# A change to a kernel

A Trainium2 kernel in Tile. Each change is traced through the code before it is run; then its result is given, and at the end why.

## The inputs

From the reference program:

~~~python
kernel_name = 'mk_adaln_ffn_d1_seqx_r4_1ecc4f'
~~~

The reference program's inputs, by name, type and shape:

~~~text
x: float32 [8, 256, 1024]
itok_B_2_6: int32 [8]
L0_cond_W_gate: float32 [2752, 1024]
L0_cond_W_up: float32 [2752, 1024]
L0_cond_W_down: float32 [1024, 2752]
L0_cond_A_gate: float32 [1, 16, 16, 1024]
L0_cond_B_gate: float32 [1, 16, 2752, 16]
L0_cond_A_up: float32 [1, 16, 16, 1024]
L0_cond_B_up: float32 [1, 16, 2752, 16]
L0_cond_A_down: float32 [1, 16, 16, 2752]
L0_cond_B_down: float32 [1, 16, 1024, 16]
L0_ffn_W_gate: float32 [1024, 8]
L0_ffn_b_gate: float32 [8]
L0_ffn_W_e: float32 [8, 1024, 1024]
L0_ffn_b_e: float32 [8, 1024]
~~~

## The kernel

This version passes the check below. Parts that the changes do not touch are left out, as marked.

~~~python
from contextlib import ExitStack
import concourse.bass as bass
import concourse.tile as tile
from concourse import mybir
from concourse.masks import make_identity
from concourse._compat import with_exitstack
F32 = mybir.dt.float32
I32 = mybir.dt.int32
BF16 = mybir.dt.bfloat16
F16 = mybir.dt.float16
AF = mybir.ActivationFunctionType
ALU = mybir.AluOpType
AX = mybir.AxisListType
P = 128
PSUM = bass.MemoryType.PSUM
B, S, H, F = 8, 256, 1024, 2752
R, RANK = 16, 16
E, TOP_K = 8, 2
T = B * S
KC = H // P
TH = T // 2
NB = 512
NTH = TH // P
FC = F // P
TAIL = FC
TW = F - FC * P
GROUPS = [[FC - 1, TAIL]] + [list(range(c, c + 4)) for c in range(0, FC - 1, 4)]
GW = [sum(TW if c == TAIL else P for c in g) for g in GROUPS]
C_OFF, C_MASK = 0, 2
C_TAIL = C_MASK + 2
C_TRI = C_TAIL + 4
C_IOTA = C_TRI + E * E
C_TOK = C_IOTA + P
C_BASE = C_TOK + T // P
C_END = C_BASE + E
C_THR = C_END + E
C_ROW = C_THR + T // P
C_SPARE = C_ROW + 1
NJ = 5
NPOS = E * NJ
C_ALL = C_SPARE + NPOS + 1
SPARE = (NJ + 1) * P
ROOM = NJ * P
NOV = max((TOP_K * T - k * ROOM) // P + k for k in range(TOP_K, TOP_K * T // ROOM + 1))
WB = KC // 2 * NB
FAR = 1 << 13
HALF = P // 2
@with_exitstack
def tile_lora_glu_then_moe(ctx: ExitStack, tc: tile.TileContext, a: dict, out: bass.AP):
    nc = tc.nc
    const = ctx.enter_context(tc.tile_pool(name="const", bufs=1))
    dramp = ctx.enter_context(tc.tile_pool(name="rows", bufs=1, space=bass.MemoryType.DRAM))
    xp = ctx.enter_context(tc.tile_pool(name="x", bufs=1))
    c0 = ctx.enter_context(ExitStack())
    wp = c0.enter_context(tc.tile_pool(name="w", bufs=2))
    up = c0.enter_context(tc.tile_pool(name="u", bufs=2))
    lp = c0.enter_context(tc.tile_pool(name="lora", bufs=1))
    lp2 = c0.enter_context(tc.tile_pool(name="lora2", bufs=1))
    actp = c0.enter_context(tc.tile_pool(name="act", bufs=2))
    condp = c0.enter_context(tc.tile_pool(name="cond", bufs=1))
    psp = ctx.enter_context(tc.tile_pool(name="ps", bufs=8, space=PSUM))
    def psum(name):
        return psp.tile([P, NB], F32, tag="ps", name=name)
    add, sub = ALU.add, ALU.subtract
    def vop(dst, x, y, op):
        nc.vector.tensor_tensor(dst, x, y, op)
    def pop(dst, x, y, op):
        nc.gpsimd.tensor_tensor(dst, x, y, op)
    xt = {}
    def load_x(h, eng, blocks):
        for kh, q in blocks:
            xt[h, kh, q] = xp.tile([P, KC // 2, NB], F32, tag=f"x{kh}{q}", name=f"x{h}_{kh}{q}")
            eng.dma_start(
                xt[h, kh, q].rearrange("p k t -> p (k t)"), a["xq"][h * 4 + kh * 2 + q]
            )
    def sums_x(h):
        t1, t2, t3 = (
            xp.tile([P, KC // 2, NB], F32, tag=f"xt{i}", name=f"xt{h}_{i}") for i in (1, 2, 3)
        )
        b11, b12, b21, b22 = (xt[h, kh, q] for kh, q in ((0, 0), (0, 1), (1, 0), (1, 1)))
        vop(t1, b12, b11, sub)
        vop(t2, b22, t1, sub)
        vop(t3, b22, b12, sub)
        xt[h, "ops"] = (b11, b21, b22, t1, t2, t3)
        return b12, b21, t2
    def last_sum_x(h, s):
        b12, b21, t2 = s
        vop(b12, b21, t2, sub)
        xt[h, "ops"] += (b12,)
    gu_w, d_w = {}, {}
    def sums_w(kind, raw, n, name):
        a11, a12, a22, a21 = (raw[:, i, :n] for i in range(4))
        s2, s3, s4 = (
            wp.tile([P, 2 * P if kind == "d" else NB], F32, tag=f"{kind}s{i}", name=f"{name}_s{i}", bufs=1)[:, :n]
            for i in (2, 3, 4)
        )
        pop(s3, a11, a21, sub)
        pop(a21, a21, a22, add)
        pop(s2, a21, a11, sub)
        pop(s4, a12, s2, sub)
        return a11, a12, a22, a21, s2, s3, s4
    def load_gu(h, c):
        raw = wp.tile([P, 4, NB], F32, tag="gu", name=f"wgu{h}_{c}")
        if c == TAIL:
            nc.sync.dma_start(
                raw.rearrange("p i n -> p (i n)")[:, : KC * P], a["W_tail"]
            )
            gu_w[h, c] = raw
            return
        nc.sync.dma_start(raw.rearrange("p i n -> p (i n)"), a["W_gu"][c])
        gu_w[h, c] = sums_w("gu", raw, NB, f"wgu{h}_{c}")
    def load_d(h, g, i):
        n = len(GROUPS[g]) // 2 * P
        raw = wp.tile([P, 4, 2 * P], F32, tag="d", name=f"wd{h}_{g}_{i}")
        nc.sync.dma_start(
            raw.rearrange("p i n -> p (i n)")[:, : 4 * n], a[f"W_d{g}"][i]
        )
        raw = raw.rearrange("p i n -> p (i n)")[:, : 4 * n].rearrange("p (i n) -> p i n", n=n)
        d_w[h, g, i] = sums_w("d", raw, n, f"wd{h}_{g}_{i}")
    idx = const.tile([P, 2], I32, name="idx")
    nc.scalar.dma_start(idx, a["idx"])
    ctab = const.tile([P, C_ALL], F32, name="ctab")
# ... lines 123 to 126 left out
    utri = const.tile([P, P], BF16, name="utri")
    nc.scalar.dma_start(utri, a["utri"])
    comb = const.tile([P, P], F32, name="comb")
    nc.scalar.dma_start(comb, a["comb"])
    wgate = const.tile([P, KC * E + 32 - E], F32, name="wgate")
    nc.scalar.dma_start(wgate, a["W_router"])
    bgate = const.tile([P, E], F32, name="bgate")
    nc.scalar.dma_start(bgate, a["b_router"].partition_broadcast(P))
    ident = const.tile([P, P], F32, name="ident")
    make_identity(nc, ident)
    ones = const.tile([P, P], BF16, name="ones")
    nc.vector.memset(ones, 1.0)
    cond_rows = dramp.tile([T, H], F32, name="cond_rows")
    idf = const.tile([P, 2], F32, name="idf")
    wrap = const.tile([P, 2], F32, name="wrap")
# ... lines 142 to 145 left out
    rowf = const.tile([P, 2, 2], F32, name="rowf")
    rowi = const.tile([P, 2, 2], I32, name="rowi")
# ... lines 148 to 153 left out
    def gather(dst, table, row):
        return nc.gpsimd.indirect_dma_start(
            out=dst,
            out_offset=None,
            in_=table,
            in_offset=bass.IndirectOffsetOnAxis(ap=row, axis=0),
        )
    def masked(dst, src):
        nc.vector.tensor_tensor(
            dst.rearrange("p (b s) -> p b s", s=S),
            src.rearrange("p (b s) -> p b s", s=S),
            ctab[:, C_MASK : C_MASK + 2].unsqueeze(2).to_broadcast([P, 2, S]),
            ALU.mult,
        )
    lora = {}
    def load_lora_gu(h):
        lora[h, "raw"] = lp.tile([P, H], F32, tag="raw", name=f"raw_gu{h}")
        gather(lora[h, "raw"], a["A_gu"], rows["gu", h])
    def load_lora_d(h):
        lora[h, "bd"] = lp2.tile([P, H], F32, tag="bd", name=f"bd{h}")
        gather(lora[h, "bd"], a["B_d"], rows["d", h])
    def load_lora_group(h, g):
        w = GW[g]
        t = lp.tile([P, NB], F32, tag="bgu", name=f"bgu{h}_{g}", bufs=2)[:, :w]
        gather(t, a[f"B_gu{g}"], rows["gu", h])
        lora[h, "bgu", g] = t
        t = lp.tile([P, NB], F32, tag="ad", name=f"ad{h}_{g}")[:, :w]
        gather(t, a[f"A_d{g}"], rows["d", h])
        lora[h, "ad", g] = t
    def lora_aT(h):
        raw = lora[h, "raw"]
        aT = lora[h, "aT"] = lp.tile([P, KC, P], F32, tag="aT", name=f"aT{h}")
        for k0 in range(0, KC, 4):
            ps = psum(f"ps_aT{h}_{k0}")
            for k in range(4):
                nc.tensor.transpose(
                    ps[:, k * P : (k + 1) * P], raw[:, (k0 + k) * P : (k0 + k + 1) * P], ident
                )
            nc.scalar.copy(aT[:, k0 : k0 + 4, :].rearrange("p k r -> p (k r)"), ps)
    def lora_t(h):
# ... lines 194 to 205 left out
        lora[h, "t"] = lp.tile([P, NB], F32, tag="t", name=f"t{h}")
        masked(lora[h, "t"], ps)
    def lora_rows(banks, w, t):
        for q in range(4):
            strip = slice(32 * q, 32 * q + 32)
            nc.tensor.matmul(
                banks[q],
                w[q][strip, :],
                t[strip, :],
                start=False,
                stop=True,
                skip_group_check=True,
            )
    def products(name, A, X, n, between=None):
        def prod(label, ai, xi, bank=None, stop=True):
            ps = psum(f"ps_{name}{label}") if bank is None else bank
            for j in range(n):
                nc.tensor.matmul(
                    ps,
                    A(ai, j),
                    X(xi, j),
                    start=(j == 0 and bank is None),
                    stop=(j == n - 1 and stop),
                    skip_group_check=True,
                )
            return ps
        p1 = prod("1", 0, 0, stop=False)
        u2 = up.tile([P, NB], F32, tag="u2", name=f"u2_{name}")
        nc.scalar.copy(u2, p1)
        p5 = prod("5", 3, 3, stop=False)
        if between is not None:
            between()
        p6 = prod("6", 4, 4)
        vop(u2, p6, u2, add)
        p7 = prod("7", 5, 5)
        u3 = up.tile([P, NB], F32, tag="u3", name=f"u3_{name}")
        vop(u3, p7, u2, add)
        vop(u2, p5, u2, add)
        prod("2", 1, 1, bank=p1, stop=False)
        p4 = prod("4", 2, 6, stop=False)
        p3 = prod("3", 6, 2, stop=False)
        return p1, p3, p4, p5, u3, u2
    acts = {}
    def act_tile(h, c, q):
        acts[h, c, q] = actp.tile([P, NB], F32, tag=f"a{q}", name=f"a{h}_{c}_{q}", bufs=6)
        return acts[h, c, q]
    def gate(sg, g):
        nc.scalar.activation(sg, g, AF.Sigmoid)
        vop(sg, g, sg, ALU.mult)
    def gate_up(h, g, c, between=None):
        bgu = lora[h, "bgu", g]
        at = GROUPS[g].index(c) * P
        t = lora[h, "t"] if (h, "t") in lora else None
        if c == TAIL:
            return gate_up_tail(h, g, bgu[:, at : at + TW])
        A, X = gu_w.pop((h, c)), xt[h, "ops"]
        X = lambda i, j: xt[h, "ops"][i][:, j, :]
        p1, p3, p4, p5, u3, u4 = products(
            f"gu{h}_{c}", lambda i, j: A[i][:, j * P : (j + 1) * P], X, KC // 2, between
        )
        lora_rows((p1, p3, p4, p5), [bgu[:, at : at + P]] * 4, lora[h, "t"])
        for q, (lo, hi) in enumerate((((None, p1), (p4, u3)), ((p3, u4), (p5, u3)))):
            sg = up.tile([P, NB], F32, tag=f"sg{q}", name=f"sg{h}_{c}_{q}")
            if q == 0:
                gate(sg, p1)
                c21 = up.tile([P, NB], F32, tag="c21", name=f"c21_{h}_{c}", bufs=1)
                vop(c21, p4, u3, add)
                vop(act_tile(h, c, q), c21, sg, ALU.mult)
            else:
                vop(u4, p3, u4, add)
                vop(u3, p5, u3, add)
                gate(sg, u4)
                vop(act_tile(h, c, q), u3, sg, ALU.mult)
    def gate_up_tail(h, g, bgu):
        w = gu_w.pop((h, TAIL)).rearrange("p i n -> p (i n)")
        for q in range(2):
            b = lp2.tile([P, 2, TW], F32, tag="btail", name=f"btail{h}_{q}")
            for m in range(2):
                col = C_TAIL + 2 * m + q
                nc.vector.tensor_scalar(b[:, m, :], bgu, ctab[:, col : col + 1], None, ALU.mult)
            ps = psum(f"ps_tail{h}_{q}")
            for k in range(KC):
# ... lines 288 to 297 left out
            sg = up.tile([P, NB], F32, tag=f"sg{q}", name=f"sgt{h}_{q}")
            gate(sg[:TW], ps[:TW])
            u = up.tile([P, NB], F32, tag="u3", name=f"ut{h}_{q}")
            nc.scalar.copy(u[:TW], ps[TW:])
            t = act_tile(h, TAIL, q)
            nc.gpsimd.memset(t[TW:], 0.0)
            vop(t[:TW], u[:TW], sg[:TW], ALU.mult)
    sums_a = {}
    def act_sums(h, g, j):
        n = len(GROUPS[g]) // 2
        ca, cb = GROUPS[g][j], GROUPS[g][j + n]
        b11, b12, b21, b22 = acts[h, ca, 0], acts[h, ca, 1], acts[h, cb, 0], acts[h, cb, 1]
        t1, t2, t3, t4 = (
            actp.tile([P, NB], F32, tag=f"at{i}", name=f"at{h}_{g}_{j}_{i}") for i in range(4)
        )
        vop(t1, b12, b11, sub)
        vop(t2, b22, t1, sub)
        vop(t3, b22, b12, sub)
        vop(t4, b21, t2, sub)
        sums_a[h, g, j] = (b11, b21, b22, t1, t2, t3, t4)
    def lora_adT(h, g):
        raw, chunks = lora[h, "ad", g], GROUPS[g]
        aT = lora[h, "adT", g] = lp2.tile([P, 4, 64], F32, tag="adT", name=f"adT{h}_{g}")
        ps = psum(f"ps_adT{h}_{g}").rearrange("p (j r) -> p j r", r=P)
        full = len(chunks) - (chunks[-1] == TAIL)
        for j, c in enumerate(chunks):
            w = TW if c == TAIL else P
            nc.tensor.transpose(ps[:w, j, :], raw[:, j * P : j * P + w], ident)
        nc.scalar.copy(aT[:, :full, :], ps[:, :full, :64])
        if full < len(chunks):
            nc.gpsimd.memset(aT[TW:, full, :], 0.0)
            nc.scalar.copy(aT[:TW, full, :], ps[:TW, full, :64])
    def lora_td(h, g):
# ... lines 331 to 343 left out
        if g == 0:
            lora[h, "td"] = lp.tile([P, NB], F32, tag="td", name=f"td{h}")
            nc.vector.tensor_copy(lora[h, "td"], ps)
        else:
            vop(lora[h, "td"], ps, lora[h, "td"], add)
    def lora_td_all(h):
        ps = psum(f"ps_tds{h}")
        nc.tensor.matmul(ps, comb, lora[h, "td"], start=True, stop=True)
        masked(lora[h, "td"], ps)
    cond = {}
    def down(h, g, i, between=None):
        n, last = len(GROUPS[g]) // 2, g == len(GROUPS) - 1
        A = d_w.pop((h, g, i))
        p1, p3, p4, p5, u3, u4 = products(
            f"d{h}_{g}_{i}",
            lambda ai, j: A[ai][:, j * P : (j + 1) * P],
            lambda xi, j: sums_a[h, g, j][xi],
            n,
            between,
        )
        if g == 0:
            for o in range(2):
                for q in range(2):
                    cond[h, 2 * i + o, q] = condp.tile(
                        [P, NB], F32, tag=f"cond{2 * i + o}_{q}", name=f"cond{h}_{2 * i + o}_{q}"
                    )
        d11, d12, d21, d22 = (cond[h, 2 * i + o, q] for o in range(2) for q in range(2))
        if last:
            bd, td = lora[h, "bd"], lora[h, "td"]
            lo, hi = (bd[:, (2 * i + o) * P : (2 * i + o + 1) * P] for o in range(2))
            lora_rows((p1, p3, p4, p5), (lo, lo, hi, hi), td)
        if g == 0:
            nc.scalar.copy(d11, p1)
            vop(d12, p3, u4, add)
            vop(d21, p4, u3, add)
            vop(d22, p5, u3, add)
            return
        vop(d11, p1, d11, add)
        for d, u in ((d12, u4), (d21, u3), (d22, u3)):
            pop(d, d, u, add)
        for d, ps in ((d12, p3), (d21, p4), (d22, p5)):
            vop(d, ps, d, add)
    sel = const.tile([P, 2, NTH, E], BF16, name="sel")
    def router_part(h, i):
        ps = psum(f"ps_route{h}_{i}")
        for q in range(4):
            c = 2 * i + q // 2
            nc.tensor.matmul(
                ps[32 * q : 32 * q + 32, :], wgate[:, c * E : c * E + 32], cond[h, c, q % 2], start=True, stop=True
            )
        if i == 0:
            lora[h, "lgT"] = up.tile([P, NB], F32, tag="c21", name=f"lgT{h}", bufs=1)
            nc.vector.tensor_copy(lora[h, "lgT"], ps)
        else:
            vop(lora[h, "lgT"], ps, lora[h, "lgT"], add)
    def router(h):
        ps = psum(f"ps_logit{h}")
        for c in range(4):
            nc.tensor.transpose(
                ps[:, c * P : (c + 1) * P], lora[h, "lgT"][:, c * P : (c + 1) * P], ident
            )
        parts = ps.rearrange("p (c m q e) -> p q c m e", m=2, q=2, e=32)
        lg = const.tile([P, 2, 4, E], F32, tag="lg", name=f"lg{h}")
        nc.vector.tensor_tensor(
            lg,
            parts[:, :, :, 0, :E],
            bgate.unsqueeze(1).unsqueeze(1).to_broadcast([P, 2, 4, E]),
            add,
        )
        nc.vector.tensor_tensor(lg, parts[:, :, :, 1, :E], lg, add)
        lg = lg.rearrange("p q c e -> p (q c) e")
        full = [P, NTH, E, E]
        own = lg.unsqueeze(3).to_broadcast(full)
        other = lg.unsqueeze(2).to_broadcast(full)
        beats, ties = (
            up.tile([P, NB], F32, tag=tag, name=f"{tag}cmp{h}").rearrange(
                "p (t e j) -> p t e j", e=E, j=E
            )
            for tag in ("u2", "u3")
        )
        tri = ctab[:, C_TRI:C_IOTA].rearrange("p (e j) -> p e j", j=E)
        nc.vector.tensor_tensor(beats, other, own, ALU.is_gt)
        nc.vector.tensor_tensor(ties, other, own, ALU.is_equal)
        nc.vector.tensor_tensor(ties, ties, tri.unsqueeze(1).to_broadcast(full), ALU.mult)
        nc.vector.tensor_tensor(beats, beats, ties, ALU.add)
        rank = const.tile([P, NTH, E], F32, tag="rank", name=f"rank{h}")
        nc.vector.tensor_reduce(rank, beats, AX.X, ALU.add)
        nc.vector.tensor_scalar(sel[:, h], rank, float(TOP_K), 1.0, ALU.is_lt, ALU.mult)
    cnt = const.tile([P, 2, E], F32, name="cnt")
    base1 = const.tile([P, E], F32, name="base1")
    NK = TOP_K * NTH
    def behind(ins, others):
        for o in others:
            tc.add_manual_dep(
                ins.ins,
                o.ins.name,
                mybir.DependencyInfo(mybir.DependencyClass.NoSync, mybir.DependencyReason.DATA),
                reason="this goes first",
            )
    def small(shape, name, dt=F32, tag=None):
        return const.tile(shape, dt, tag=tag or name, name=name)
    def lower_higher(pos):
        slot = small([P, TOP_K, NTH], "slot")
        both = small([P, NTH], "both")
        nc.vector.tensor_reduce(slot[:, 1, :], pos, AX.X, ALU.max)
        nc.vector.tensor_reduce(both, pos, AX.X, ALU.add)
        vop(slot[:, 0, :], both, slot[:, 1, :], sub)
        return slot.rearrange("p k t -> p (k t)")
    def tokens(h, slot, n, tile_tags, lanes, pool=up):
        def onehot(tag, name):
            return pool.tile([P, 2 * NB], F16, tag=tag, name=name, bufs=2)
        tilei = small([P, NK], "tilei", I32)
        tilef = small([P, NK], "tilef")
        lane = small([P, NK], "lane")
        nc.vector.tensor_copy(tilei, slot)
        nc.vector.tensor_scalar(tilei, tilei, 7, None, ALU.arith_shift_right)
        nc.vector.tensor_copy(tilef, tilei)
        nc.vector.scalar_tensor_tensor(lane, tilef, -float(P), slot, ALU.mult, add)
        tile1, tok1 = (
            onehot(tag, f"{nm}{h}_{n}")[:, : NK * n].rearrange("p (k t) -> p k t", t=n)
            for nm, tag in zip(("tile1", "tok1"), tile_tags)
        )
        iota = ctab[:, C_IOTA : C_IOTA + P]
        nc.vector.tensor_tensor(
            tile1,
            tilef.unsqueeze(2).to_broadcast([P, NK, n]),
            iota[:, :n].unsqueeze(1).to_broadcast([P, NK, n]),
            ALU.is_equal,
        )
        number = ctab[:, C_TOK + h * NTH : C_TOK + (h + 1) * NTH]
        pop(
            tok1.rearrange("p (k t) n -> p k t n", k=TOP_K),
            tile1.rearrange("p (k t) n -> p k t n", k=TOP_K),
            number.unsqueeze(1).unsqueeze(3).to_broadcast([P, TOP_K, NTH, n]),
            ALU.mult,
        )
        lane1 = {}
        for c in range(0, NK, 8):
            lane1[c] = onehot(lanes[c // 8], f"lane{h}_{n}_{c}").rearrange(
                "p (k t) -> p k t", t=P
            )
            nc.vector.tensor_tensor(
                lane1[c],
                lane[:, c : c + 8].unsqueeze(2).to_broadcast([P, 8, P]),
                iota.unsqueeze(1).to_broadcast([P, 8, P]),
                ALU.is_equal,
            )
        def product(first=()):
            bank = psum(f"ps_token{h}_{n}")[:, :n]
            for k in range(NK):
                ins = nc.tensor.matmul(
                    bank,
                    lane1[k // 8 * 8][:, k % 8, :],
                    tok1[:, k, :],
                    start=(k == 0),
                    stop=(k == NK - 1),
                )
                if k == 0:
                    behind(ins, first)
            return bank, ins
        return product
    token0 = const.tile([P, NPOS], F32, name="token0")
    gidx = const.tile([P, NPOS], I32, name="gidx")
    sidx = const.tile([P, NPOS], I32, name="sidx")
    parts = const.tile([P, 4], I32, name="parts")
    gidx0, sidx0, gidx1, sidx1 = (parts[:, i : i + 1] for i in range(4))
    cnti = const.tile([P, E + 1], I32, name="cnti")
    def indices(g, s, token, spare):
        n = token.shape[-1]
        nc.vector.tensor_scalar(g, token, -1.0, 0.0, add, ALU.max)
        empty = small([P, NPOS], "empty")[:, :n]
        nc.vector.scalar_tensor_tensor(empty, token, 1.0, spare, ALU.is_lt, ALU.mult)
        return nc.vector.scalar_tensor_tensor(s, token, -1.0, empty, add, add)
    def places(h, first=()):
        s2 = sel[:, h].rearrange("p t e -> p (t e)")
        ps = psum(f"ps_place{h}")[:, : NTH * E]
        ins = nc.tensor.matmul(ps, utri, s2, start=True, stop=False, skip_group_check=True)
        behind(ins, first)
        for d in range(1, NTH):
            nc.tensor.matmul(
# ... lines 524 to 529 left out
            )
        slots = small([P, NTH, E], "lg")
        base = base1 if h else ctab[:, C_BASE : C_BASE + E]
        vop(
            slots,
# ... lines 535 to 539 left out
    def route(h, first=(), middle=()):
        slots = places(h, first)
        pc = psum(f"ps_count{h}")[:, :E]
        for t in range(NTH):
            last = nc.tensor.matmul(pc, ones, sel[:, h, t, :], start=(t == 0), stop=(t == NTH - 1))
        for part in middle:
            last = part([last])
        full = [P, NTH, E]
        end = ctab[:, C_END : C_END + E]
        pos = small(full, "rank")
        vop(pos, slots, end.unsqueeze(1).to_broadcast(full), ALU.is_ge)
        nc.vector.scalar_tensor_tensor(pos, pos, float(FAR), slots, ALU.mult, add)
        vop(pos, pos, sel[:, h], ALU.mult)
        slot = lower_higher(pos)
        spare = ctab[:, C_SPARE : C_SPARE + NPOS + 1]
        if h == 0:
            vop(base1, pc, ctab[:, C_BASE : C_BASE + E], add)
            nc.vector.tensor_copy(cnt[:, 0], pc)
            nc.vector.tensor_scalar(
                cnti[:, E:], cnt[:, 0, :1], float(P), 1.0, ALU.is_lt, ALU.mult
            )
            product = tokens(h, slot, NPOS, ("sg0", "sg1"), ("sg0", "sg1"))
            def rest():
                nc.vector.tensor_copy(token0, product()[0])
                indices(gidx0, sidx0, token0[:, :1], spare[:, :1])
            return rest
        bank, last = tokens(h, slot, NPOS, ("u3", "u3"), ("u2", "u2"))([last])
        token = small([P, NPOS], "token")
        vop(token, bank, token0, add)
        ins = indices(gidx, sidx, token, spare[:, :NPOS])
        ins2 = nc.vector.tensor_tensor(cnt[:, 1], pc, cnt[:, 0], add)
        behind(ins2, [ins])
        nc.vector.tensor_copy(cnti[:, :E], cnt[:, 1])
        second = small([P, 1], "second")
        behind(nc.vector.tensor_copy(second, bank[:, :1]), [ins2])
        indices(gidx1, sidx1, second, spare[:, NPOS:])
        return last
    def rows_part(h, i, first=()):
        for t in range(0, NTH, 2):
            ps = psum(f"ps_row{h}_{i}_{t}")
            for u in range(2):
                for o in range(2):
                    ins = nc.tensor.transpose(
                        ps[:, (2 * u + o) * P : (2 * u + o + 1) * P],
                        cond[h, 2 * i + o, t // 4][:, (t % 4 + u) * P : (t % 4 + u + 1) * P],
                        ident,
                    )
                    if t + u + o == 0:
                        behind(ins, first)
            tag = f"{'a' if h else 'sg'}{t // 2 % 2}"
            bufs = 6 if h else 2
            row = (actp if h else up).tile(
                [P, 2, 2 * P], F32, tag=tag, name=f"row{h}_{i}_{t}", bufs=bufs
            )
            nc.scalar.copy(row.rearrange("p u c -> p (u c)"), ps)
            t0 = h * TH + t * P
            nc.sync.dma_start(
                cond_rows[t0 : t0 + 2 * P, 2 * i * P : (2 * i + 2) * P].rearrange(
                    "(u p) c -> p u c", p=P
                ),
                row,
            )
        return ins
    W, WS, bias = {}, {}, {}
    W[0] = None
    def load_e(e):
        m = e % 2
        if m == 0 and W[0] is None:
            W[0] = {
                (kh, nh): xp.tile([P, WB], F32, tag=f"x{kh}{nh}", name=f"we_{kh}{nh}")
# ... lines 610 to 612 left out
            WS[0] = [xp.tile([P, WB], F32, tag=f"xt{i}", name=f"ws_{i}") for i in (1, 2, 3)]
# ... lines 614 to 616 left out
        ]
    def sums_e(e, which, first=()):
        b11, b12, b21, b22 = (W[e % 2][kh, nh] for kh in range(2) for nh in range(2))
        t = WS[e % 2]
        for i in which:
            x, y = ((b12, b11), (b22, t[0]), (b22, b12), (b21, t[1]))[i]
            behind(nc.vector.tensor_tensor(t[i], x, y, sub), first)
    lo, hi = slice(0, HALF), slice(HALF, P)
    adds, earlier = [], []
    issued = []
    def indirect(dst, src, col):
        return nc.gpsimd.indirect_dma_start(
            out=dst,
            out_offset=None,
            in_=src,
            in_offset=bass.IndirectOffsetOnAxis(ap=col, axis=0),
        )
    def relu(dst, src):
        nc.scalar.activation(dst, src, AF.Relu, scale=1.0 / TOP_K)
    def rows_transposed(g, gT, st, i):
        for k0 in range(0, KC, 4):
            ps = psum(f"ps_g{i}_{k0}")
            for k in range(4):
                nc.tensor.transpose(
                    ps[:, k * P : (k + 1) * P], g[:, (k0 + k) * P : (k0 + k + 1) * P], ident
                )
            nc.scalar.copy(gT[:, k0 : k0 + 4, :].rearrange("p k t -> p (k t)"), ps)
        if st is None:
            return gT
        a11, a12, a21, a22 = (
            gT[:, kh * 4 : kh * 4 + 4, rows] for rows in (lo, hi) for kh in range(2)
        )
        s1, s2, s3, s4 = (st[:, i] for i in range(4))
        vop(s1, a21, a22, add)
        vop(s2, s1, a11, sub)
        vop(s3, a11, a21, sub)
        issued.append(nc.vector.tensor_tensor(s4, a12, s2, sub))
        return a11, a12, a22, s1, s2, s3, s4
    def strassen(i, A, blocks, t, b1, b0, new, first=()):
        a11, a12, a22, s1, s2, s3, s4 = A
        b11, b12, b21, b22 = (blocks[kh, nh] for kh in range(2) for nh in range(2))
        t1, t2, t3, t4 = t
        px, py, pz, pw = (psum(f"ps_{n}{i}") for n in "xyzw")
        one = [(px[lo], a11, b11, k, k == 0, True) for k in range(4)]
        one += [(py[lo], s4, b22, k, k == 0, k == 3) for k in range(4)]
        one += [(pz[lo], s3, t3, k, k == 0, k == 1) for k in (0, 1)]
        one += [(px[lo], a12, b21, k, False, k == 3) for k in range(4)]
        two = [(py[hi], s1, t1, k, k == 0, k == 3) for k in range(4)]
        two += [(pz[hi], s2, t2, k, k == 0, k == 3) for k in range(4)]
        two += [(pw[hi], s3, t3, k, k == 2, k == 3) for k in (2, 3)]
        two += [(px[hi], a22, t4, k, k == 0, k == 3) for k in range(4)]
        u, v, y = new("u"), new("v"), new("y")
        for n, pair in enumerate(zip(one, two)):
            for dst, w, x, k, start, stop in pair:
                ins = nc.tensor.matmul(
                    dst,
                    w[:, k, :],
                    x[:, k * NB : (k + 1) * NB],
                    start=start,
                    stop=stop,
                    skip_group_check=True,
                )
                if n == 0:
                    behind(ins, first)
            if n == 3:
                vop(u[lo], px[lo], b1[lo], add)
        vop(u[lo], pz[hi], u[lo], add)
        vop(v[lo], py[hi], u[lo], add)
        vop(u[lo], pz[lo], u[lo], add)
        vop(v[hi], pw[hi], u[lo], add)
        z1 = new("z1")
        vop(z1, py, v, add)
        relu(y[:, NB:], z1)
        z0 = new("z0")
        vop(z0, px, b0, add)
        vop(z0[hi], z0[hi], v[hi], add)
        relu(y[:, :NB], z0)
        return y
    def sum_bias(dst, b, first=()):
        b0, b1 = b[:, :NB], b[:, NB:]
        behind(nc.vector.tensor_copy(dst[lo], b0[lo]), first)
        behind(nc.vector.tensor_tensor(dst[hi], b0[hi], b1[hi], sub), first)
    def add_rows(y, n, col):
        added = nc.gpsimd.indirect_dma_start(
            out=out,
            out_offset=bass.IndirectOffsetOnAxis(ap=col[:n], axis=0),
            in_=y[:n],
            in_offset=None,
            compute_op=ALU.add,
        )
        for w in earlier:
            tc.add_manual_dep(
                added.ins,
                w.ins.name,
                mybir.DependencyInfo(mybir.DependencyClass.Sync, mybir.DependencyReason.DATA),
                reason="the output's rows",
            )
        for w in adds:
            tc.declare_no_dep(added.ins, w.ins, reason="other tokens of the same expert")
        behind(added, issued)
        return added
    pre = {}
    def pre_loads():
        rows = wp.tile([P, 4, NB], F32, tag="gu", name="pre_rows").rearrange("p i n -> p (i n)")
        pre["g"], pre["gT"] = rows[:, :H], rows[:, H:].rearrange("p (k t) -> p k t", t=P)
        pre["b"] = lp.tile([P, H], F32, tag="raw", name="pre_b")
        indirect(pre["g"], cond_rows[:TH, :], gidx0)
        nc.scalar.dma_start(pre["b"], a["b_e"][:1, :].partition_broadcast(P))
    def pre_sums():
        pre["b0"] = up.tile([P, NB], F32, tag="sg0", name="pre_b0")
        sum_bias(pre["b0"], pre["b"])
    def pre_rows():
        t4 = wp.tile([P, 4, NB], F32, tag="gu", name="pre_t4").rearrange("p i n -> p (i n)")
        WS[0].append(t4)
        sums_e(0, (3,))
        st = lp.tile([P, 4, KC // 2, HALF], F32, tag="aT", name="pre_s")
        pre["A"] = rows_transposed(pre["g"], pre["gT"], st, "pre")
        issued.clear()
    def pre_tile(first):
        tags = {"u": ("bgu", 2), "v": ("bgu", 2), "z1": ("ad", 1), "z0": ("t", 1)}
        def new(kind):
            if kind == "y":
                return pre["g"]
            tag, bufs = tags[kind]
            return lp.tile([P, NB], F32, tag=tag, name=f"pre_{kind}", bufs=bufs)
        y = strassen("pre", pre["A"], W[0], WS[0], pre["b"][:, NB:], pre["b0"], new, first)
        return add_rows(y, P, sidx0)
    load_lora_gu(0)
    NG, NI = len(GROUPS), KC // 2
    x_sums = {}
    for h in range(2):
        done = set()
        def group_loads(g):
            if g < NG and (h, "bgu", g) not in lora:
                load_lora_group(h, g)
        def one_gate_up(g, c, between=None):
            if c in done or c == TAIL:
                return
            done.add(c)
            if (h, c) not in gu_w:
                load_gu(h, c)
            gate_up(h, g, c, between)
        def begin():
            if h == 0:
                lora_aT(h)
            lora_t(h)
            load_gu(h, TAIL)
            gate_up_tail(h, 0, lora[h, "bgu", 0][:, P : P + TW])
            last_sum_x(h, x_sums[h])
            if h == 1:
                finish(0)
        def finish(h):
            router_part(h, NI - 1)
            router(h)
            rows_part(h, NI - 1)
        for g, chunks in enumerate(GROUPS):
            group_loads(g)
# ... lines 774 to 786 left out
            for j in range(len(chunks) // 2):
                act_sums(h, g, j)
            last = g == NG - 1
            if h == 0 and g == 1:
                earlier[:] = [
                    tc.keep_in_program_order(nc.gpsimd.dma_start(o, x))
                    for o, x in ((out[:T, :], a["x"]), (out[T:, :], a["x"][:SPARE, :]))
                ]
                load_lora_gu(1)
            if h == 0 and last:
                load_x(1, nc.gpsimd, ((0, 0), (0, 1), (1, 1), (1, 0)))
            for i in range(NI):
                load_d(h, g, i)
                def between():
                    if i == 0:
                        lora_td_all(h)
                    else:
                        router_part(h, i - 1)
                        if h == 0:
                            rows_part(h, i - 1)
                down(h, g, i, between if last else None)
                if h == 1 and g == 1:
                    if i == 0:
                        tokens0 = route(0)
                    elif i == 2:
                        tokens0()
                if h == 1 and last:
                    if i == 0:
                        load_e(0)
                        pre_loads()
                        sums_e(0, (0,))
                        pre_sums()
                    elif i == 1:
                        sums_e(0, (2, 1))
                    elif i == 2:
                        pre_rows()
                if h == 0 and last and i == 1:
                    lora_aT(1)
                    x_sums[1] = sums_x(1)
                if h == 0 and last and i == 2:
                    load_gu(1, GROUPS[0][0])
            if h == 0 and last:
                load_lora_d(1)
    router_part(1, NI - 1)
    router(1)
    last = rows_part(1, 0, [rows_part(1, NI - 1)])
    last = route(1, [last], [lambda first, i=i: rows_part(1, i, first) for i in (1, 2)])
    adds.append(pre_tile([last]))
    c0.close()
    wep = ctx.enter_context(tc.tile_pool(name="we", bufs=1))
    gp = ctx.enter_context(tc.tile_pool(name="gathered", bufs=3))
    pools = (gp, wep)
    braw = [pools[m].tile([P, H], F32, name=f"b{m}", bufs=1) for m in range(2)]
    bsum = [pools[m].tile([P, NB], F32, name=f"bsum{m}", bufs=1) for m in range(2)]
    W[1] = {
        (kh, nh): wep.tile([P, WB], F32, name=f"we1_{kh}{nh}") for nh in range(2) for kh in range(2)
    }
    WS[0][3] = gp.tile([P, WB], F32, name="ws_4", bufs=1)
    WS[1] = [wep.tile([P, WB], F32, name=f"ws1_{i}") for i in range(4)]
    def load_bias(e):
        nc.sync.dma_start(braw[e % 2], a["b_e"][e : e + 1, :].partition_broadcast(P))
    gathered = {}
    def load_rows(i, col):
        gathered[i] = gp.tile([P, H], F32, tag="g", name=f"g{i}")
        issued.append(indirect(gathered[i], cond_rows, col))
    def transposed(i, sums=True):
        gT = gp.tile([P, KC, P], F32, tag="gT", name=f"gT{i}")
        st = None
        if sums:
            st = gp.tile([P, 4, KC // 2, HALF], F32, tag="s", name=f"s{i}", bufs=3)
        return gT, rows_transposed(gathered.pop(i), gT, st, i)
    def out_tile(name):
        return gp.tile([P, H], F32, tag="y", name=f"y{name}", bufs=2)
    def whole(i, A, m):
        def new(kind):
            if kind == "y":
                return out_tile(i)
            return gp.tile([P, NB], F32, tag=kind[0], name=f"{kind}_{i}", bufs=2)
        return strassen(i, A, W[m], WS[m], braw[m][:, NB:], bsum[m], new)
    def plain(i, gT, m, parts):
        n, cols = P // parts, H // max(parts, 2)
        y = out_tile(f"{i}_{parts}")
        for half in range(2 if parts == 1 else 1):
            strips = [(half, slice(0, P))] if parts == 1 else [
                (j, slice(j * n, (j + 1) * n)) for j in range(parts)
            ]
            ps = psum(f"ps_e{i}_{parts}_{half}")
            for k in range(KC):
                for j, lanes in strips:
                    nh, c = divmod(j * cols, NB)
                    c += k % 4 * NB
                    nc.tensor.matmul(
                        ps[lanes, :cols],
                        gT[:, k, :n],
                        W[m][k // 4, nh][:, c : c + cols],
                        start=(k == 0),
                        stop=(k == KC - 1),
                    )
            z = gp.tile([P, NB], F32, tag="z", name=f"z{i}_{parts}_{half}", bufs=2)
            for j, lanes in strips:
                at = j * cols
                vop(z[lanes, :cols], ps[lanes, :cols], braw[m][lanes, at : at + cols], add)
                relu(y[:n, at : at + cols], z[lanes, :cols])
        return y
    def value(table, i):
        return nc.values_load(
            table[:1, i : i + 1], skip_runtime_bounds_check_because="worked out on VectorE"
        )
    def empty_tile(i, col):
        y = out_tile(f"{i}_none")
        nc.vector.memset(y[: HALF // 2], 0.0)
        return add_rows(y, HALF // 2, col)
    def one_tile(i, n, at, gT, A):
        m, col = i // NJ % 2, columns(i)[1]
        done = []
        with tc.If(n > at + HALF) as full:
            done.append(add_rows(whole(i, A, m), P, col))
        if at < 0:
            with full.Else():
                done.append(empty_tile(i, col))
            return done
        with full.Else():
            with tc.If(n > at + HALF // 2) as half:
                done.append(add_rows(plain(i, gT, m, 2), HALF, col))
            with half.Else():
                with tc.If(n > at) as some:
                    done.append(add_rows(plain(i, gT, m, 4), HALF // 2, col))
                with some.Else():
                    done.append(empty_tile(i, col))
        return done
    def columns(i):
        if i == NJ - 1:
            return gidx1, sidx1
        c = i + 1 if i < NJ else i
        return gidx[:, c : c + 1], sidx[:, c : c + 1]
    AHEAD = 4
    for i in range(3):
        load_rows(i, columns(i)[0])
    load_bias(0)
    first = list(issued)
    sums_e(0, (3,), first)
    ready = {i: transposed(i) for i in range(2)}
    sum_bias(bsum[0], braw[0], issued)
    for e in range(E):
        n = value(cnti, e)
        for j in range(NJ):
            i = e * NJ + j
            if i == 0:
                load_rows(3, columns(3)[0])
            if i + AHEAD < NPOS:
                load_rows(i + AHEAD, columns(i + AHEAD)[0])
            if i == NJ - 1:
                tile_done = one_tile(i, value(cnti, E), -HALF, *ready.pop(i))
            else:
                tile_done = one_tile(i, n, (j + (e == 0)) * P, *ready.pop(i))
            adds += tile_done
            issued.clear()
            if e + 1 < E:
                if j == 0:
                    for ins in load_e(e + 1):
                        if e == 0:
                            for row in first:
                                tc.add_manual_dep(
# ... lines 950 to 953 left out
                                    ),
                                    reason="rows first",
                                )
                    load_bias(e + 1)
                else:
                    sums_e(e + 1, ((), (0, 2), (1, 3), (), ())[j], tile_done)
            for k in ((i + 2,), (i + 2,), (i + 2, i + 3), (), (i + 2,))[j]:
                if k < NPOS:
                    ready[k] = transposed(k)
            if e + 1 < E and j == 3:
                sum_bias(bsum[(e + 1) % 2], braw[(e + 1) % 2], tile_done)
        earlier[:] = adds
        adds.clear()
    NTT = T // P
    op = ctx.enter_context(tc.tile_pool(name="over", bufs=1))
    def osmall(shape, name, dt=F32):
        return op.tile(shape, dt, tag=name, name=name)
    over = osmall([P, E, NTT], "over")
    ins = nc.vector.tensor_tensor(
        over,
        cnt[:, 1].unsqueeze(2).to_broadcast([P, E, NTT]),
        ctab[:, C_THR : C_THR + NTT].unsqueeze(1).to_broadcast([P, E, NTT]),
        ALU.is_gt,
    )
    behind(ins, earlier)
    ntile = osmall([P, E], "ntile")
    nc.vector.tensor_reduce(ntile, over, AX.X, add)
    novf = osmall([P, 1], "novf")
    nc.vector.tensor_reduce(novf, ntile, AX.X, add)
    nov = const.tile([P, 1], I32, name="nov")
    nc.vector.tensor_copy(nov, novf)
    nover = value(nov, 0)
    with tc.If(nover > 0):
        before = osmall([P, E, E], "before")
# ... lines 988 to 1000 left out
        )
        token = osmall([P, NPOS], "token")[:, :NOV]
        for h in range(2):
            full = [P, NTH, E]
# ... lines 1005 to 1011 left out
            nc.vector.scalar_tensor_tensor(pos, pos, float(FAR), sel[:, h], add, ALU.mult)
            bank = tokens(h, lower_higher(pos), NOV, ("u", "u"), ("v", "v"), gp)()[0]
            if h == 0:
                nc.vector.tensor_copy(token, bank)
            else:
                vop(token, bank, token, add)
        ogidx, osidx, owidx = (osmall([P, NOV], n, I32) for n in ("ogidx", "osidx", "owidx"))
        spare = ctab[:, C_SPARE + NPOS : C_SPARE + NPOS + 1]
        indices(ogidx, osidx, token, spare.to_broadcast([P, NOV]))
        past = osmall([P, NOV, E - 1], "past")
        nc.vector.tensor_tensor(
# ... lines 1023 to 1032 left out
        with ExitStack() as nested:
            for t in range(NOV):
                if t:
                    nested.enter_context(tc.If(nover > t))
                col = owidx[:, t : t + 1]
                for (kh, nh), dst in W[0].items():
                    indirect(dst, a[f"W_e{kh}{nh}"], col)
                indirect(braw[0], a["b_e128"], col)
                load_rows(NPOS + t, ogidx[:, t : t + 1])
                y = plain(NPOS + t, transposed(NPOS + t, False)[0], 0, 1)
                earlier[:] = [add_rows(y, P, osidx[:, t : t + 1])]
                issued.clear()
def kernel(
# ... lines 1046 to 1049 left out
):
# ... lines 1051 to 1053 left out
    def rows_of_A(m):
        return np.asarray(m)[0].reshape(R * RANK, -1)
    def rows_of_B(m):
        return np.asarray(m)[0].transpose(0, 2, 1).reshape(R * RANK, -1)
# ... lines 1058 to 1061 left out
    ctab[:, C_OFF + 1] = p % RANK
    ctab[:, C_MASK : C_MASK + 2] = 0.5 * ((p // RANK)[:, None] % 2 == np.arange(2))
    ctab[:, C_TAIL : C_TAIL + 4] = strip[:, None] == np.arange(4)
    ctab[:, C_TRI:C_IOTA] = (np.arange(E)[None, :] < np.arange(E)[:, None]).reshape(-1)
    ctab[:, C_IOTA:C_TOK] = p
    ctab[:, C_TOK:C_BASE] = (np.arange(T) + 1).reshape(-1, P).T
# ... lines 1068 to 1070 left out
    ctab[:, C_ROW] = p
    region = np.append(np.arange(NPOS) % NJ, NJ)
    ctab[:, C_SPARE:] = T + 1 + p[:, None] + region * P
    batch = (strip % 2) * 2 + (p // RANK) % 2
    batch = np.stack([batch, batch + 4], axis=1)
    def blocks(m, rows, cols):
        m = m[rows]
        return m.reshape(-1, P, m.shape[1])[:, :, cols].transpose(1, 0, 2).reshape(P, -1)
# ... lines 1079 to 1087 left out
    router = np.zeros((P, KC * E + 32 - E), np.float32)
    router[:, : KC * E] = blocks(np.asarray(L0_ffn_W_gate), slice(0, H), slice(0, E))
    K0, K1 = slice(0, H // 2), slice(H // 2, H)
    ins = {
# ... lines 1092 to 1094 left out
        "xq": np.stack(
            [
                blocks(xT, k, slice(t0, t0 + NB))
                for h in range(2)
                for k in (K0, K1)
# ... lines 1100 to 1104 left out
        "W_gu": np.stack(
            [
                np.concatenate(
                    [
                        blocks(w, k, slice(c * P, (c + 1) * P))
                        for w, k in ((WgT, K0), (WgT, K1), (WuT, K1), (WuT, K0))
                    ],
# ... lines 1112 to 1115 left out
        ),
        "W_tail": blocks(
            np.concatenate([WgT[:, FC * P :], WuT[:, FC * P :]], axis=1), slice(0, H), slice(0, P)
        ),
        "W_router": router,
        "b_router": np.asarray(L0_ffn_b_gate),
        "comb": (p[:, None] % 64 == p[None, :] % 64).astype(np.float32),
        "utri": (p[:, None] < p[None, :]).astype(mybir.dt.np(BF16)),
    }
    w = np.asarray(L0_ffn_W_e).reshape(E, 2, KC // 2, P, 2, NB).transpose(1, 4, 0, 3, 2, 5)
# ... lines 1126 to 1130 left out
    for g, chunks in enumerate(GROUPS):
# ... lines 1132 to 1139 left out
        ins[f"W_d{g}"] = np.stack(
            [
                np.concatenate(
                    [
                        blocks(WdT, f, slice((2 * i + o) * P, (2 * i + o + 1) * P))
                        for o, f in ((0, fa), (0, fb), (1, fb), (1, fa))
                    ],
# ... lines 1147 to 1153 left out
    for name, v in ins.items():
        v = np.ascontiguousarray(v)
        arrays[f"in_{name}"] = v
        aps[name] = nc.dram_tensor(
            f"in_{name}", v.shape, mybir.dt.from_np(v.dtype), kind="ExternalInput"
        ).ap()
    out = nc.dram_tensor("out", (T + SPARE, H), F32, kind="ExternalOutput").ap()
# ... lines 1161 to 1165 left out
~~~

## The check

Each version is built for the chip and then run in the instruction-level simulator with its race detector on. The run must end, and the outputs must be finite and agree with the reference within bounds. A version can fail by a data race, a semaphore race, a deadlock, NaN or inf, wrong values, a read of memory that it has not written, or a refusal by the build. The simulator fills memory that was never written with NaN and refuses most reads of bytes that still belong to an earlier tile. Tile gives a tile its slot at its first write; tiles of one tag take their slots in the order in which the code first writes them, while other ready work may be reordered; a deadlock over slots is found when the kernel is built.

## Change 1, to the kernel above

~~~diff
--- before.py
+++ after.py
@@ -563,17 +563,20 @@
                 nc.vector.tensor_copy(token0, product()[0])
                 indices(gidx0, sidx0, token0[:, :1], spare[:, :1])
             return rest
-        bank, last = tokens(h, slot, NPOS, ("u3", "u3"), ("u2", "u2"))([last])
-        token = small([P, NPOS], "token")
-        vop(token, bank, token0, add)
-        ins = indices(gidx, sidx, token, spare[:, :NPOS])
-        ins2 = nc.vector.tensor_tensor(cnt[:, 1], pc, cnt[:, 0], add)
-        behind(ins2, [ins])
-        nc.vector.tensor_copy(cnti[:, :E], cnt[:, 1])
-        second = small([P, 1], "second")
-        behind(nc.vector.tensor_copy(second, bank[:, :1]), [ins2])
-        indices(gidx1, sidx1, second, spare[:, NPOS:])
-        return last
+        product = tokens(h, slot, NPOS, ("u3", "u3"), ("u2", "u2"))
+        def rest(first):
+            bank, last = product(first)
+            token = small([P, NPOS], "token")
+            vop(token, bank, token0, add)
+            ins = indices(gidx, sidx, token, spare[:, :NPOS])
+            ins2 = nc.vector.tensor_tensor(cnt[:, 1], pc, cnt[:, 0], add)
+            behind(ins2, [ins])
+            nc.vector.tensor_copy(cnti[:, :E], cnt[:, 1])
+            second = small([P, 1], "second")
+            behind(nc.vector.tensor_copy(second, bank[:, :1]), [ins2])
+            indices(gidx1, sidx1, second, spare[:, NPOS:])
+            return last
+        return last, rest
     def rows_part(h, i, first=()):
         for t in range(0, NTH, 2):
             ps = psum(f"ps_row{h}_{i}_{t}")
@@ -652,7 +655,7 @@
         vop(s3, a11, a21, sub)
         issued.append(nc.vector.tensor_tensor(s4, a12, s2, sub))
         return a11, a12, a22, s1, s2, s3, s4
-    def strassen(i, A, blocks, t, b1, b0, new, first=()):
+    def strassen(i, A, blocks, t, b1, b0, new, first=(), between=None):
         a11, a12, a22, s1, s2, s3, s4 = A
         b11, b12, b21, b22 = (blocks[kh, nh] for kh in range(2) for nh in range(2))
         t1, t2, t3, t4 = t
@@ -676,8 +679,10 @@
                     stop=stop,
                     skip_group_check=True,
                 )
-                if n == 0:
+                if n in (0, 8):
                     behind(ins, first)
+            if n == 7 and between is not None:
+                first = [between([ins])]
             if n == 3:
                 vop(u[lo], px[lo], b1[lo], add)
         vop(u[lo], pz[hi], u[lo], add)
@@ -704,6 +709,8 @@
             in_offset=None,
             compute_op=ALU.add,
         )
+        return ordered(added)
+    def ordered(added):
         for w in earlier:
             tc.add_manual_dep(
                 added.ins,
@@ -732,14 +739,16 @@
         st = lp.tile([P, 4, KC // 2, HALF], F32, tag="aT", name="pre_s")
         pre["A"] = rows_transposed(pre["g"], pre["gT"], st, "pre")
         issued.clear()
-    def pre_tile(first):
+    def pre_tile(first, between):
         tags = {"u": ("bgu", 2), "v": ("bgu", 2), "z1": ("ad", 1), "z0": ("t", 1)}
         def new(kind):
             if kind == "y":
                 return pre["g"]
             tag, bufs = tags[kind]
             return lp.tile([P, NB], F32, tag=tag, name=f"pre_{kind}", bufs=bufs)
-        y = strassen("pre", pre["A"], W[0], WS[0], pre["b"][:, NB:], pre["b0"], new, first)
+        y = strassen(
+            "pre", pre["A"], W[0], WS[0], pre["b"][:, NB:], pre["b0"], new, first, between
+        )
         return add_rows(y, P, sidx0)
     load_lora_gu(0)
     NG, NI = len(GROUPS), KC // 2
@@ -830,8 +839,8 @@
     router_part(1, NI - 1)
     router(1)
     last = rows_part(1, 0, [rows_part(1, NI - 1)])
-    last = route(1, [last], [lambda first, i=i: rows_part(1, i, first) for i in (1, 2)])
-    adds.append(pre_tile([last]))
+    last, rest = route(1, [last], [lambda first, i=i: rows_part(1, i, first) for i in (1, 2)])
+    adds.append(pre_tile([last], rest))
     c0.close()
     wep = ctx.enter_context(tc.tile_pool(name="we", bufs=1))
     gp = ctx.enter_context(tc.tile_pool(name="gathered", bufs=3))
@@ -892,10 +901,8 @@
         return nc.values_load(
             table[:1, i : i + 1], skip_runtime_bounds_check_because="worked out on VectorE"
         )
-    def empty_tile(i, col):
-        y = out_tile(f"{i}_none")
-        nc.vector.memset(y[: HALF // 2], 0.0)
-        return add_rows(y, HALF // 2, col)
+    def empty_tile():
+        return ordered(nc.gpsimd.dma_start(out[T + SPARE - P :, :P], ident))
     def one_tile(i, n, at, gT, A):
         m, col = i // NJ % 2, columns(i)[1]
         done = []
@@ -903,7 +910,7 @@
             done.append(add_rows(whole(i, A, m), P, col))
         if at < 0:
             with full.Else():
-                done.append(empty_tile(i, col))
+                done.append(empty_tile())
             return done
         with full.Else():
             with tc.If(n > at + HALF // 2) as half:
@@ -912,7 +919,7 @@
                 with tc.If(n > at) as some:
                     done.append(add_rows(plain(i, gT, m, 4), HALF // 2, col))
                 with some.Else():
-                    done.append(empty_tile(i, col))
+                    done.append(empty_tile())
         return done
     def columns(i):
         if i == NJ - 1:
~~~

### Trace

1. The hunks, in order.
   - `route(1)`: the token product, `token`, `gidx`/`sidx`, `cnt[:, 1]`, `cnti`, `second` and `gidx1`/`sidx1` move into `rest(first)`. `route` returns `last, rest`. Two PSUM tiles of tag `ps` (the token bank and `pc`) and `up` tags u2/u3 are involved.
   - `strassen` takes `between`, called after pair n == 7. `behind` is applied at n 0 and 8.
   - `add_rows` is split. The dependency part becomes `ordered(added)`.
   - `pre_tile` takes and passes `between`. The caller unpacks two values.
   - `empty_tile()` loses its y tile, memset and accumulate. It is now a plain gpsimd DMA of `ident` into `out[T + SPARE - P :, :P]`. Both call sites change.

2. Where does the callback land? `one` has 4+4+2+4 = 14 entries and `two` has 4+4+2+4 = 14, so n runs 0..13. At n = 7 the pair is (py[lo], k=3) and (pz[hi], k=3). `between([ins])` then issues the 16 token matmuls (NK = 2*8), the first behind the n=7 matmul. At n = 8 both matmuls of the pair (pz[lo] and pw[hi]) go behind the last token matmul. For `whole`, `first=()` and `between=None`, so the added test does nothing.

3. Can the PSUM slots lock? First writes run px and py (n=0), pz (n=4), token bank, then pw (n=8). `pc` is also still live, because `cnt[:, 1]` reads it in `rest`. That makes px, py, pz, pw, token and pc, six of eight. The earlier row banks are freed by their `nc.scalar.copy`. The token bank waits on nothing later than itself, so no cycle forms.

4. Do the one-hot tiles survive until the moved product? `tokens` still runs inside `route`. tile1/tok1 take both u3 slots, with 16*40 = 640 of 1024 F16 elements used in tok1. The two lane1 tiles take both u2 slots. After `route`, `pre_tile` allocates only from `lp` (bgu, ad, t) and reuses `pre["g"]`. No later first write claims u2 or u3 before `c0.close()`. The bytes stand.

5. Are the moved results written before they are read? `pre_tile` scatters with `sidx0`, which `route(0)` wrote through `tokens0()`. `gidx`, `sidx`, `gidx1` and `cnti` are first read by `load_rows(0..2)` and `value(cnti, e)`, after `pre_tile` returned. `spare`, `pc`, `slot` and `product` are locals of that one `route` call, so the closure sees the right ones. On VectorE the u add at n == 3 comes before the token work and reads only px[lo], which needs no token result. This part closes.

6. Does the split drop a wait? `ordered` keeps the loop over `earlier` with Sync, the loop over `adds` with `declare_no_dep`, and `behind(added, issued)`, and it returns `added`. Indirect adds are treated as before. The new user is the plain DMA of `empty_tile`, which gets the same three.

7. Operands of the new DMA. `out` has T + SPARE = 2048 + 768 = 2816 rows, so the target is rows 2688..2815, columns 0..127, in bounds. `ident` is [128, 128] F32 in SBUF and written at the start. No cast takes place. GpSimd may issue it.

8. Which rows did the tiles of one expert use before? `indices` gives an unused lane the row -1 + T + 1 + p + region*P = 2048 + p + 128*region, with `region = np.arange(NPOS) % NJ` and NJ for the last column. Expert 0: the pre tile has region 0, i = 0..3 use columns 1..4 (regions 1..4), and i = 4 uses `sidx1`, region 5. Expert 1: i = 5..9 have regions 0..4. Within an expert no two tiles share a spare row, and token rows are distinct. That is what made `declare_no_dep(..., reason="other tokens of the same expert")` sound.

9. What does the new write use? Always rows 2688..2815, region 5, whichever tile is empty. Question: can two instructions of one expert touch those rows with the dependency declared away?
   - Expert 0, i = 3: `at` = (3+1)*128 = 512. If `cnti[0]` <= 512 the innermost `Else` issues the plain DMA, and `adds += tile_done` records it.
   - Expert 0, i = 4: `at` = -64 and n = `cnti[E]`, which is 1 only if expert 0 has fewer than 128 tokens in the first half of 1024. Otherwise the test n > 0 fails and the `Else` issues the same plain DMA to the same rows. If it is 1, `add_rows` through `sidx1` accumulates into region 5 for its unused lanes.
   - Expert 3 (middle), i = 15..19: `at` = 0, 128, 256, 384, 512. If its count is at most 384, j = 3 and j = 4 both write region 5. Expert 7 (last) is alike.

10. Does anything still order them? For the second DMA, `earlier` names only the previous expert's instructions, and `adds` holds the first one under `declare_no_dep`. `issued` gives only NoSync edges. The old version rotated `y` over two slots, which also tied tile i to i+2; that link went with the memset, and `ident` is never rewritten, so no slot wait remains. Both go out from GpSimd, but the Trainium skill's DMA page says that two DMAs through the same engine or queue are not ordered in their writes and only the completion semaphore orders them. The next `If` reads `n` or `cnti`, neither of which waits on that DMA. Equal data does not remove the overlap.

11. Does the overlap occur on the data? The mean load is 2*2048/8 = 512 per expert. Expert 0 at or below 512 is about an even chance by itself, with i = 4 nearly always empty. Any other expert at or below 384 adds to it. The half and quarter tiles and the overflow path suggest that uneven counts were expected. The actual counts are not printed.

12. Other readers of region 5: the overflow adds come after `earlier[:] = adds` and carry Sync edges, and the initial fill of `out` is ordered by `earlier` through expert 0. Whether the final check looks at spare rows lies in left-out lines of `kernel`; identity values are finite in any case.

13. Weighing. The moved token work holds in slots, order and names. The weak point is the shared target of `empty_tile`: two empty tiles of one expert write rows 2688..2815 with their dependency declared away. It needs counts that produce two such tiles, which is likely but not certain. The forecast is a data race on `out`; a pass remains possible if no expert yields two.

Verdict before the run: it fails with a data race (chance of passing: 36 in 100).

### Result

The version failed with a data race.

~~~text
RaceCondition: Single-core race (core 0)
WRITE(out) without proper synchronization with prior op WRITE(out) that updates DMASW0_49 to 112, but this WRITE only waited on DMASW0_49 >= 96. Both are SDMA packets (numbered per (queue, engine) ring, over the whole run, in the order their producers registered them): prior is packets on SWDGE queue 0 (qPoolDynamic) engines 0,1,2,3,4,5,6,7,8,9,10,11,12,13,14,15 (#48 on engine 0); current is packets on SWDGE queue 0 (qPoolDynamic) engines 0,1,2,3,4,5,6,7,8,9,10,11,12,13,14,15 (#49 on engine 0): same ring (engine 0), but no packet from #48 up to (not including) #49 carries DMB or WB, and a bit  [cut]
Prior Instruction I-6908 :  PL DMACopy wait:S[DMASW0_49]>=96 out=[dt.float32@out_set+2752512:[[1024, 128], [1, 128]]] in=[dt.float32@ident_113_set:[[128, 128], [1, 128]]] queue=qPoolDynamic mode=Copy oob_is_err=True cce_op=AluOpType.bypass single_packet=False ant_dge_precooked=False  update:S[DMASW0_49]+=16
Current Instruction I-6973 :  PL DMACopy wait:S[DMASW1_49]>=96 out=[dt.float32@out_set+2752512:[[1024, 128], [1, 128]]] in=[dt.float32@ident_113_set:[[128, 128], [1, 128]]] queue=qPoolDynamic mode=Copy oob_is_err=True cce_op=AluOpType.bypass single_packet=False ant_dge_precooked=False  update:S[DMASW1_49]+=16
~~~

## Trying a fix

Step 9 names this fault, step 10 the missing wait. Offset 2752512 over row length 1024 is row 2688 in both DMAs. The prior raises DMASW0_49 to 112, while the current one is covered only to 96. Each empty tile needs its own tile's spare region. The message is cut.

~~~diff
--- before.py
+++ after.py
@@ -902,6 +902,8 @@
             table[:1, i : i + 1], skip_runtime_bounds_check_because="worked out on VectorE"
         )
-    def empty_tile():
-        return ordered(nc.gpsimd.dma_start(out[T + SPARE - P :, :P], ident))
+    def empty_tile(i):
+        region = i + 1 if i < NJ else i % NJ
+        row = T + region * P
+        return ordered(nc.gpsimd.dma_start(out[row : row + P, :P], ident))
     def one_tile(i, n, at, gT, A):
         m, col = i // NJ % 2, columns(i)[1]
@@ -911,5 +913,5 @@
         if at < 0:
             with full.Else():
-                done.append(empty_tile())
+                done.append(empty_tile(i))
             return done
         with full.Else():
@@ -920,5 +922,5 @@
                     done.append(add_rows(plain(i, gT, m, 4), HALF // 2, col))
                 with some.Else():
-                    done.append(empty_tile())
+                    done.append(empty_tile(i))
         return done
     def columns(i):
~~~

Expert 0 then writes regions 1 to 5 and every later expert regions 0 to 4, matching the spare rows of each tile's own add. Region 5 ends at row 2816, so it stays in bounds. Writes within an expert are disjoint, and `earlier` orders successive experts. The remaining risk is a hidden race between a plain write and an accumulate, or one in the moved token work; both look orderly in the code. Chance of passing: 84 in 100.

The patched version passed the check.

The pass, not run on a chip, confirms that disjoint rows end the race of two empty copies and that the moved token work passes on these inputs. The patch cures the fault: it adds no wait, leaves the tiles of one expert unordered, and keeps the plain copy without a tile, memset or accumulate. The last row of region 5 is 2815; the 2816 named in the try is the exclusive end of the slice. It gives up only the single fixed target. Both call sites are mended. The clash with unused lanes of `sidx1` goes too, though no run tested it alone.

## Why change 1 failed

`declare_no_dep` within one expert is sound where the tiles' writes to `out` share no row, or where something else orders the writes that do. The change sent every empty tile to rows 2688 to 2815, and nothing else orders two such copies. Before the change each tile wrote through its own `col`, whose unused lanes `indices` sends to that tile's spare region, and the rows of real tokens are distinct.

For this pair the code shows identical bytes written twice, so order cannot change the result on a chip (not run); only the checker objects.

The trace in hindsight. The forecast before the run was right, and by the real cause: steps 8 to 10 decided it.

Five wordings are false, and none changes the finding.
- Step 4, "allocates only from `lp`": `strassen` also takes four `psp` banks, and `rest` takes one more plus `const` tiles.
- Step 5, "reads only px[lo]": the add also reads `b1[lo]`, which is a slice of `pre["b"]`.
- Step 5, "are first read by `load_rows(0..2)` and `value(cnti, e)`": that holds for `gidx` and `cnti` only. `gidx1` is first read by `load_rows(4, ...)` and `sidx` by the adds of `one_tile`; both still come after `pre_tile`.
- Step 10, "names only the previous expert's instructions": for expert 0 `earlier` holds the two initial fills of `out`.
- Step 10, "tied tile i to i+2": in the old code one `one_tile` call made four tiles of tag `y` over its branches (two where `at < 0`), and two slots alone do not tie every second tile.

Step 11 guessed the counts; the result shows that two such copies did occur. Step 12 left the comparison of spare rows to unseen lines; the pass does not say whether they are compared.

To carry over. When a scatter to per-tile dummy rows is replaced by a write to one fixed place, check whether a `declare_no_dep` relied on those rows being distinct within the group.
